# A change to a kernel

A Trainium2 kernel in raw Bass. Each change is traced through the code before it is run; then its result is given, and at the end why.

## The inputs

From the reference program:

~~~python
kernel_name = 'mk_conv_preact_d2_conv_nchw1024_r2_dc38d5'
_drawn_inputs = setup_inputs
def setup_inputs(seed: int=0):
    np.random.seed(seed)
    _w = jnp.asarray
    def _rec_inputs():
        import jax
        import jax.numpy as jnp
        _gk = jax.random.key(seed)
        x = -0.000125 + 0.9999 * jax.random.normal(jax.random.fold_in(_gk, 1), (8, 512, 32, 32), jnp.float32)
        return x
    x = _rec_inputs()
    def _L0_conv_setup():
        import jax, jax.numpy as jnp
        import numpy as np
        CS = 5
        PAD = CS // 2
        EPS = 1e-12
        key = jax.random.key(seed)
        k1, k2, k3 = jax.random.split(key, 3)
        B, C, H, W = (8, 512, 32, 32)
        OC, INC = (512, C + CS * CS)
        feature = jax.random.normal(k1, (B, C, H, W), dtype=jnp.float32)
        conv_w = jax.random.normal(k2, (OC, INC), dtype=jnp.float32) * 0.02
        conv_b = jax.random.normal(k3, (OC,), dtype=jnp.float32) * 0.02
        return {'feature': feature, 'conv_w': conv_w, 'conv_b': conv_b}
    _L0_conv_all = _L0_conv_setup()
    _L0_conv_in = {k: v for k, v in _L0_conv_all.items() if k in ('conv_w', 'conv_b')}
    del _L0_conv_all
    def _L1_conv_setup():
        import jax, jax.numpy as jnp
        import numpy as np
        K = 5
        PAD = K // 2
        EPS = 1e-12
        key = jax.random.key(seed)
        k1, k2, k3 = jax.random.split(key, 3)
        b, c, h, w = (8, 512, 32, 32)
        out_ch = 512
        feature = jax.random.normal(k1, (b, c, h, w), dtype=jnp.float32)
        conv_w = jax.random.normal(k2, (out_ch, c + K * K), dtype=jnp.float32) * 0.02
        conv_b = jax.random.normal(k3, (out_ch,), dtype=jnp.float32) * 0.02
        return {'feature': feature, 'conv_w': conv_w, 'conv_b': conv_b}
    _L1_conv_all = _L1_conv_setup()
    _L1_conv_in = {k: v for k, v in _L1_conv_all.items() if k in ('conv_w', 'conv_b')}
    del _L1_conv_all
    return {'x': x, 'L0_conv_conv_w': _L0_conv_in['conv_w'], 'L0_conv_conv_b': _L0_conv_in['conv_b'], 'L1_conv_conv_w': _L1_conv_in['conv_w'], 'L1_conv_conv_b': _L1_conv_in['conv_b']}
def setup_inputs(seed=0):
    import zlib
    import numpy as np
    out = dict(_drawn_inputs(seed))
    spreads = {}
    factors = {'L0_conv_conv_b': 4.569, 'L1_conv_conv_b': 4.788}
    for name, (base, spread) in spreads.items():
        noise = np.random.default_rng([zlib.crc32(name.encode()), seed]).standard_normal(out[name].shape)
        drawn = base * np.exp(spread * noise) if base else spread * noise
        out[name] = jnp.asarray(drawn.astype(out[name].dtype))
    for name, factor in factors.items():
        out[name] = (out[name] * factor).astype(out[name].dtype)
    return out
~~~

## The kernel

This version passes the check below. Parts that the changes do not touch are left out, as marked.

~~~python
from contextlib import ExitStack
import concourse.bass as bass
from concourse import mybir
ALU = mybir.AluOpType
ACT = mybir.ActivationFunctionType
AX = mybir.AxisListType
F32 = mybir.dt.float32
F16 = mybir.dt.float16
I32 = mybir.dt.int32
P = 128
HALF = 512
BATCHES, LAYERS = 8, 2
UNITS = BATCHES * LAYERS
TEAM = 4
RING = 4
XRING = 5
V_SCALE = 256.0
W_SCALE = 1024.0
def unit_layer(u):
    return u // TEAM % LAYERS
def unit_batch(u):
    return u // (LAYERS * TEAM) * TEAM + u % TEAM
ORDER = [(unit_layer(u), unit_batch(u)) for u in range(UNITS)]
assert sorted(ORDER) == [(l, b) for l in range(LAYERS) for b in range(BATCHES)]
def build(nc, x, w0, b0, w1, b1, out):
    B, C, HI, WI = x.shape
    PIX = HI * WI
    KT = C // P
    CI = w0.shape[1]
    S = 5
    R = S // 2
    NS = S * S
    GROUP = C // 32
    TR, TC = 8, 16
    DOWN, ACROSS = HI // TR, WI // TC
    BLOCKS = DOWN * ACROSS
    BR, BC = TR + 2 * R, TC + 2 * R
    BAND = BR * BC
    PAIRS = DOWN
# ... lines 40 to 44 left out
    RN_ROW = NS
    BACK = NS + 1
    NROWS = BACK + NS
    HALVES = 2
    FOLD = BLOCKS // HALVES
    H_PART = 64
# ... lines 51 to 59 left out
    ROWS_SZ = (NS + 1) * PSZ + S * A_PITCH
    WL_PITCH = BLOCKS * BAND + 4
    HL_PITCH = TC * (WL_PITCH + 1) - BC
# ... lines 63 to 68 stand in the diff
    biases = (b0, b1)
    x_v = x.rearrange("b (t p) h w -> b p t (h w)", p=P)
    out_v = out.rearrange("b (t p) h w -> b p t (h w)", p=P)
    ctx = ExitStack()
    with ctx:
        def sb(name, shape, dt):
            return ctx.enter_context(nc.sbuf_tensor(name, shape, dt))
        def ps(name, shape, dt):
            return ctx.enter_context(nc.psum_tensor(name, shape, dt))
        def sem(name):
            return ctx.enter_context(nc.semaphore(name))
        band_dram = nc.dram_tensor("band_dram", (2, GSZ), F32)
        rows_dram = nc.dram_tensor("rows_dram", (2, ROWS_SZ), F32)
        xs = sb("xs", [P, XRING, KT, PIX], F32)
        opnd = sb("opnd", [P, RING, 2, KT, PIX], F16)
        wh = sb("wh", [P, LAYERS, KT, C], F16)
        strips = sb("strips", [P, KT, ACROSS, HI * TC], F16)
        whh = sb("whh", [P, LAYERS, KT, C], F16)
        wl = sb("wl", [P, LAYERS, KT, C], F16)
        wvol = sb("wvol", [P, LAYERS, C], F16)
        vol = sb("vol", [P, 2, PIX], F16)
        v2 = sb("v2", [P, 2, PIX], F32)
# ... lines 91 to 100 left out
        act_out = sb("act_out", [P, 2, HALF], F32)
        ident = sb("ident", [P, P], F32)
        avg = sb("avg", [P, P], F32)
        stats = sb("stats", [P, KT, 2, BN], F32)
        mv = sb("mv", [P, KT, 2], F32)
        gmv = sb("gmv", [P, KT, 2], F32)
# ... lines 107 to 117 left out
        wmax = sb("wmax", [P, LAYERS, KT], F32)
        wup = sb("wup", [P, LAYERS, KT], F32)
        wdown = sb("wdown", [P, LAYERS, KT], F32)
        bias = sb("bias", [P, LAYERS, KT], F32)
# ... lines 122 to 136 stand in the diff
        w_low = sem("w_low")
        bn_step = sem("bn_step")
        group_avg = sem("group_avg")
        gn_step = sem("gn_step")
        gn_root = sem("gn_root")
        high = sem("high")
        twice = sem("twice")
        low = sem("low")
        stripped = sem("stripped")
        gram = sem("gram")
        band_sb = sem("band_sb")
# ... lines 148 to 152 left out
        rows_a = sem("rows_a")
# ... lines 154 to 156 left out
        corr_step = sem("corr_step")
        vol_in = sem("vol_in")
        conv = sem("conv")
        relu = sem("relu")
        x_sum = sem("x_sum")
        CONSTS = 10
        BN_STEPS = KT + KT + 2
        GN_STEPS = 11
        RN_STEPS = 8
# ... lines 166 to 172 stand in the diff
            if value > 0:
                eng.wait_ge(s, value)
        def ring_slot(b):
            return b % XRING
        def valid(u):
            return 0 <= u < UNITS
        def image(a):
            return a.rearrange("p (h w) -> p h w", w=WI)
        def framed(a):
            return a.rearrange("p (h w) -> p h w", w=PW)
        def held_rows(p):
            return max(p * TR - R, 0), min((p + 1) * TR + R, HI)
        def gram_at(u, p):
# ... lines 186 to 205 stand in the diff
            arrived = mirror_in if k >= EARLY else first_mirror_in
            base = k % 2 * ROWS_SZ
            run = QRUN - 2 * R
            rn_row = base + RN_ROW * PSZ
# ... lines 210 to 235 left out
        @block.sync
        def _(sp):
            def load(b):
# ... lines 239 to 247 stand in the diff
                    for t in tiles:
                        sp.wait_ge(x_sum, GROUPS * u + 2 * t + 2)
                        sp.dma_start(out_v[b, :, t, :], xs[:, ring_slot(b), t, :]).then_inc(x_out[t], 16)
            def tiles_in(u):
                b = unit_batch(u) + XRING if valid(u) and unit_layer(u) == 1 else BATCHES
                if b < BATCHES:
                    for t in range(KT):
                        sp.wait_ge(x_out[t], 16 * (b - XRING + 1))
                        sp.dma_start(xs[:, ring_slot(b), t, :], x_v[b, :, t, :]).then_inc(x_in[ring_slot(b)][t], 16)
            def band_through_dram(k):
# ... lines 258 to 265 left out
                for h in range(HALVES):
                    src = bass.AP(band_dram, q * GSZ + h * FOLD * BAND,
                                  [[WL_PITCH + 1, P], [BAND, FOLD], [1, REACH]])
                    sp.dma_start(skew[:, h:BLOCKS:HALVES, :], src).then_inc(skew_in, 16)
            def rows_to_dram(k):
                sp.wait_ge(rows_a, k + 1)
                wait(sp, corr_step, CORR_STEPS * (k - 1))
                base = k % 2 * ROWS_SZ
                for h in range(HALVES):
                    top = base + h * HALF_PSZ
                    at, n = h * H_PART, slice(h * (FRAME - HALF_PSZ), h * (FRAME - HALF_PSZ) + HALF_PSZ)
                    sp.dma_start(bass.AP(rows_dram, top, [[PSZ, NS + 1], [1, HALF_PSZ]]),
# ... lines 278 to 308 stand in the diff
        def _(pool):
            pool.memset(avg[:, :], 1.0 / GROUP).then_inc(const_step, 1)
            pool.memset(ident[:, :], 0.0).then_inc(const_step, 1)
            pool.wait_ge(const_step, 2)
            avg_v = avg[:, :].rearrange("p (g c) -> p g c", c=GROUP)
            pool.affine_select(out=avg_v, in_=avg_v, compare_op=ALU.is_ge, fill=0.0, base=0,
# ... lines 315 to 323 left out
            pool.memset(band[:, :, :], 0.0).then_inc(const_step, 1)
            pool.memset(vol[:, :, :], 0.0).then_inc(const_step, 1)
            pool.memset(wvol[:, :, :], 0.0).then_inc(const_step, 1)
# ... lines 327 to 334 stand in the diff
                    pool.wait_ge(w_high, W_HIGHS * l + t + 1)
                    pool.tensor_scalar(whh[:, l, t, :], wh[:, l, t, :], 0.5, 1.0, ALU.mult, ALU.mult
                                       ).then_inc(w_half, 1)
# ... lines 338 to 369 stand in the diff
                c0 = 0 if c == 0 else WI - HELD
                at = c * HALF // 2
# ... lines 372 to 388 stand in the diff
                if p == 0:
                    pe.wait_ge(high, KT * (u + 1))
# ... lines 391 to 406 stand in the diff
                for m in range(KT):
                    cols = slice(n * P, (n + 1) * P) if n < KT else slice(C, CI)
                    last = pe.transpose(bank[0:cols.stop - cols.start, m * P:(m + 1) * P],
                                        w_raw[l][:, m, cols], ident[:, :])
# ... lines 411 to 479 stand in the diff
                    job = group_of(k, j)
                    if job is None:
# ... lines 482 to 494 stand in the diff
            act.activation(carrier[:, 0:1], ident[:, 0:1], ACT.Sqrt)
            def high_weights(l, n):
# ... lines 497 to 502 stand in the diff
                                   ).then_inc(w_high, 1)
            def deviations(u):
                act.wait_ge(gn_step, GN_STEPS * u + 4)
                act.activation(gstd[:, :], gvar[:, :], ACT.Sqrt).then_inc(gn_root, 1)
            def norm_tile(u, t):
                if t == 0:
                    act.wait_ge(gn_step, GN_STEPS * (u + 1))
# ... lines 510 to 517 stand in the diff
                if p == 0:
                    wait(act, band_out, 16 * PAIRS * u)
                r0, r1 = held_rows(p)
                bp, gp = band[:, p, :], gram_at(u, p)
                dst = bass.AP(bp.tensor, bp.offset + (r0 - (p * TR - R)) * BC + R,
                              [list(bp.ap[0]), [BAND - R, ACROSS], [BC, r1 - r0], [1, HELD]])
                src = bass.AP(gp.tensor, gp.offset,
                              [list(gp.ap[0]), [HALF // 2, ACROSS], [HELD, r1 - r0], [1, HELD]])
                act.activation(dst, src, ACT.Copy).then_inc(band_sb, 1)
            def lengths(u):
                act.wait_ge(rn_step, RN_STEPS * u + 1)
                act.activation(nrm[:, :], nsq[:, :], ACT.Sqrt).then_inc(rn_root, 1)
            def rows_out_of_psum(u):
# ... lines 531 to 594 stand in the diff
                    if valid(k + 1):
                        deviations(k + 1)
                    band_out_of_psum(k, 1)
                    if valid(k + 1):
                        norm_tile(k + 1, 0)
                    band_out_of_psum(k, 2)
                    band_out_of_psum(k, 3)
                    if valid(k + 1):
                        double_tile(k + 1, 0)
# ... lines 604 to 610 stand in the diff
                        double_tile(k + 1, j + 1)
                    if j == NORM_AT and valid(k):
                        lengths(k)
                    if j == TURN_AT and valid(k):
# ... lines 615 to 621 stand in the diff
                b = unit_batch(u)
                if unit_layer(u) == 0:
                    dve.wait_ge(x_in[ring_slot(b)][t], 16 * (b // XRING + 1))
                else:
                    dve.wait_ge(x_sum, GROUPS * (u - TEAM) + 2 * t + 2)
                for h in range(2):
                    last = dve.bn_stats(stats[:, t, h, :], xs[:, ring_slot(b), t, h * HALF:(h + 1) * HALF])
                last.then_inc(bn_step, 1)
            def stats_done(u):
                base = BN_STEPS * u
                wait(dve, group_avg, u)
                dve.wait_ge(bn_step, base + KT)
                for t in range(KT):
                    dve.bn_aggr(mv[:, t, :], stats[:, t, :, :].rearrange("p h s -> p (h s)")).then_inc(bn_step, 1)
                dve.wait_ge(bn_step, base + 2 * KT)
                dve.tensor_tensor(gtmp[:, :], mv[:, :, 0], mv[:, :, 0], ALU.mult).then_inc(bn_step, 1)
                dve.wait_ge(bn_step, base + 2 * KT + 1)
                dve.tensor_tensor(mv[:, :, 1], mv[:, :, 1], gtmp[:, :], ALU.add).then_inc(bn_step, 1)
# ... lines 640 to 646 stand in the diff
                dve.wait_ge(gn_step, base + 2)
                dve.tensor_tensor(gvar[:, :], gmv[:, :, 1], gtmp[:, :], ALU.subtract).then_inc(gn_step, 1)
                dve.wait_ge(gn_step, base + 3)
                dve.tensor_scalar(gvar[:, :], gvar[:, :], 0.0, 1e-5, ALU.max, ALU.add).then_inc(gn_step, 1)
                dve.wait_ge(gn_root, u + 1)
                dve.reciprocal(grs[:, :], gstd[:, :]).then_inc(gn_step, 1)
                dve.wait_ge(gn_step, base + 5)
                dve.tensor_tensor(gtmp[:, :], grs[:, :], grs[:, :], ALU.mult).then_inc(gn_step, 1)
# ... lines 655 to 660 left out
                dve.scalar_tensor_tensor(out=affine[:, 0, 0, :], in0=grs[:, :], scalar=V_SCALE, in1=gtmp[:, :],
                                         op0=ALU.mult, op1=ALU.mult).then_inc(gn_step, 1)
                dve.wait_ge(gn_step, base + 9)
                dve.scalar_tensor_tensor(out=affine[:, 0, 1, :], in0=gmv[:, :, 0], scalar=-1.0,
                                         in1=affine[:, 0, 0, :], op0=ALU.mult, op1=ALU.mult).then_inc(gn_step, 1)
                dve.wait_ge(gn_step, base + 10)
                dve.tensor_scalar(affine[:, 1, :, :], affine[:, 0, :, :], 2.0, None, ALU.mult).then_inc(gn_step, 1)
            def low_tile(u, t):
# ... lines 669 to 675 stand in the diff
                dve.tensor_copy(strips[:, t, :, :].rearrange("p c (h w) -> p c h w", w=TC),
                                opnd[:, u % RING, 0, t, :].rearrange("p (h c w) -> p c h w", c=ACROSS, w=TC)
                                ).then_inc(stripped, 1)
            def correlation(k):
                base = CORR_STEPS * k
                o, m, far, near = (framed(a[:, :])[:, :, 0:WI] for a in (own, mirror, rn_far, rn_own))
                total = image(corr[:, :])
                wait_views(dve, k)
                dve.tensor_tensor(m, m, near, ALU.mult).then_inc(corr_step, 1)
                dve.tensor_tensor(o, o, far, ALU.mult).then_inc(corr_step, 1)
                dve.wait_ge(corr_step, base + 2)
                dve.tensor_tensor(total, o, m, ALU.add).then_inc(corr_step, 1)
                dve.wait_ge(corr_step, base + 3)
                wait(dve, vol_in, 16 * VOL_PARTS * k)
                dve.tensor_scalar(corr_h[:, 0, :], corr[:, :], V_SCALE / 2, None, ALU.mult).then_inc(corr_step, 1)
                dve.wait_ge(corr_step, base + 4)
                dve.scalar_tensor_tensor(out=corr_h[:, 1, :], in0=corr[:, :], scalar=V_SCALE / 2,
                                         in1=corr_h[:, 0, :], op0=ALU.mult, op1=ALU.subtract).then_inc(corr_step, 1)
            def neighbours(k):
                base = RN_STEPS * k
# ... lines 696 to 708 left out
                dve.tensor_tensor(nbr[:, :, RN_ROW], rn0[:, :], rtmp[:, :], ALU.mult).then_inc(rn_step, 1)
                dve.wait_ge(rn_step, base + 6)
                sk, n = skew[:, :, :], nbr[:, :, :]
                scale = bass.AP(n.tensor, n.offset + RN_ROW, [list(n.ap[0]), [H_PART, BLOCKS], [0, S], [0, S]])
                for at, first, step_ in ((0, 0, 1), (BACK, REACH - 1, -1)):
                    src = bass.AP(sk.tensor, sk.offset + first,
                                  [list(sk.ap[0]), [REACH, BLOCKS], [step_, S], [step_ * BC, S]])
                    dst = bass.AP(n.tensor, n.offset + at, [list(n.ap[0]), [H_PART, BLOCKS], [S, S], [1, S]])
# ... lines 717 to 735 stand in the diff
                    dve.tensor_tensor(wl[:, l, n, :], w_turned_at(l, n), wh[:, l, n, :], ALU.subtract
                                      ).then_inc(w_low, 1)
                    return
                dve.wait_ge(w_high, W_HIGHS * (l + 1))
                dve.tensor_tensor(wvol[64:64 + NS, l, :], w_turned_at(l, n)[0:NS, :], wvol[0:NS, l, :],
                                  ALU.subtract).then_inc(w_low, 1)
            def added(u, g):
                m, n = g // 2, g % 2
# ... lines 744 to 765 stand in the diff
            for t in range(KT):
# ... lines 767 to 808 stand in the diff
                if valid(k + 1):
                    for t in range(2):
                        low_tile(k + 1, t)
                        strip_tile(k + 1, t)
# ... lines 813 to 819 stand in the diff
                    if j in (1, 2) and valid(k + 1):
                        low_tile(k + 1, j + 1)
                    if valid(k + 1):
                        for t in {1: (2,), 3: (3,)}.get(j, ()):
                            strip_tile(k + 1, t)
# ... lines 825 to 837 stand in the diff
    import concourse.bacc as _bacc
    from concourse import mybir as _mybir
# ... lines 840 to 851 left out
~~~

## The check

Each version is built for the chip and then run in the instruction-level simulator with its race detector on. The run must end, and the outputs must be finite and agree with the reference within bounds. A version can fail by a data race, a semaphore race, a deadlock, NaN or inf, wrong values, a read of memory that it has not written, or a refusal by the build. The simulator fills memory that was never written with NaN and refuses most reads of bytes that still belong to an earlier tile.

## Change 1, to the kernel above

~~~diff
--- before.py
+++ after.py
@@ -63,6 +63,7 @@
     GSZ = TR * HL_PITCH + TC
     HELD = TC + R
     GROUPS = 2 * KT
+    BANKS = 5
     BN = 6
     assert (B, UNITS) == (BATCHES, B * LAYERS) and BAND * 2 <= HALF and ACROSS == 2 and TR * TC == P
     weights = (w0, w1)
@@ -122,15 +123,17 @@
         w_raw = [a[:, 0:KT * CI].rearrange("p (t n) -> p t n", t=KT) for a in (
             opnd[:, RING - 1, :, :, :].rearrange("p a t n -> p (a t n)").bitcast(F32),
             xs[:, XRING - 1, :, :].rearrange("p t n -> p (t n)"))]
-        conv_ps = ps("conv_ps", [P, 4, HALF], F32)
+        conv_ps = ps("conv_ps", [P, BANKS, HALF], F32)
         gram_ps = ps("gram_ps", [P, 2, HALF], F32)
-        turn_ps = ps("turn_ps", [P, 2, HALF], F32)
+        turn_ps = ps("turn_ps", [P, HALF], F32)
         const_step = sem("const_step")
-        w_in = [sem(f"w_in{l}") for l in range(LAYERS)]
+        w_in = [[sem(f"w_in{l}_{m}") for m in range(KT)] for l in range(LAYERS)]
+        bias_in = [sem(f"bias_in{l}") for l in range(LAYERS)]
         x_in = [[sem(f"x_in{q}_{t}") for t in range(KT)] for q in range(XRING)]
         x_out = [sem(f"x_out{t}") for t in range(KT)]
         w_step = sem("w_step")
         w_scaled = sem("w_scaled")
+        w_scaled_act = sem("w_scaled_act")
         w_turned = sem("w_turned")
         w_high = sem("w_high")
         w_half = sem("w_half")
@@ -166,7 +169,7 @@
         CORR_STEPS = 5
         VOL_PARTS = 3
         VIEWS = 3 + QUARTERS
-        W_STEPS = 5
+        W_STEPS = KT + 5
         W_HIGHS = KT + 2
         W_LOWS = KT + 1
         def wait(eng, s, value):
@@ -186,20 +189,26 @@
             return conv_ps[:, p, :] if u == 0 else gram_ps[:, p % 2, :]
         def w_turned_at(l, n):
             if l == 0:
-                return gram_ps[:, n, :] if n < 2 else conv_ps[:, n - 2, :]
+                return gram_ps[:, n, :] if n < 2 else conv_ps[:, 6 - n, :]
             return gram_ps[:, n % 2, :]
+        def v2_at(u, t):
+            return xs[:, TEAM - 1, t - 2, :] if u < 2 and t >= 2 else v2[:, t % 2, :]
+        def v2_free(u, t):
+            if u < 2:
+                return KT * (u - 1) + t + 1
+            return KT + t + 1 if u == 2 and t < 2 else KT * u + t - 1
         STEADY = 3
-        SLOTS = UNITS + 2
-        TURN_AT = 6
+        SLOTS = UNITS + 1
+        TURN_AT = 5
         NORM_AT = 2
-        W1_MAX_SLOT, W1_SLOT, W1_AT = 3, 4, 3
+        W1_MAX_SLOT, W1_SLOT, W1_AT = 2, 3, 2
         V2_ON_POOL = (0, 1, 2)
-        HOLD = 1
         EARLY = 2
-        W_ON_POOL = (range(KT), range(KT))
+        def first_group(k):
+            return min(max(7 * k - 1, GROUPS * (k - 1)), GROUPS * UNITS)
         def group_of(k, j):
-            u = k - 2 if j < 4 else k - 1
-            return (u, (j + 4) % GROUPS) if valid(u) and u > 0 else None
+            i = first_group(k) + j
+            return divmod(i, GROUPS) if i < first_group(k + 1) else None
         def views_from_dram(eng, k):
             eng.wait_ge(rows_out, 64 * (k + 1))
             wait(eng, corr_step, CORR_STEPS * k)
@@ -239,9 +248,11 @@
                 for t in range(KT):
                     sp.dma_start(xs[:, ring_slot(b), t, :], x_v[b, :, t, :]).then_inc(x_in[ring_slot(b)][t], 16)
             def load_weights(l):
-                sp.dma_start(w_raw[l], weights[l].rearrange("(t p) c -> p t c", p=P)).then_inc(w_in[l], 16)
+                for m in range(KT):
+                    sp.dma_start(w_raw[l][:, m, :], weights[l][m * P:(m + 1) * P, :]).then_inc(w_in[l][m], 16)
+            def load_bias(l):
                 with nc.allow_non_contiguous_dma(reason="512 bias values, once"):
-                    sp.dma_start(bias[:, l, :], biases[l].rearrange("(t p) -> p t", p=P)).then_inc(w_in[l], 16)
+                    sp.dma_start(bias[:, l, :], biases[l].rearrange("(t p) -> p t", p=P)).then_inc(bias_in[l], 16)
             def tiles_out(u, tiles):
                 if valid(u) and unit_layer(u) == 1:
                     b = unit_batch(u)
@@ -278,31 +289,35 @@
                                  rows[at:at + NS + 1, n]).then_inc(rows_out, 16)
                     sp.dma_start(bass.AP(rows_dram, top + (NS + 1) * PSZ, [[A_PITCH, S], [B_PITCH, S], [1, HALF_PSZ]]),
                                  rows[at + BACK:at + NROWS, n]).then_inc(rows_out, 16)
+            load_weights(0)
             load(0)
-            load_weights(0)
+            load_bias(0)
             load(1)
+            load(2)
+            load_bias(1)
+            load_weights(1)
             band_through_dram(0)
-            load(2)
             rows_to_dram(0)
             views_from_dram(sp, 0)
+            sp.wait_ge(low, 2 * KT)
+            load(TEAM - 1)
             band_through_dram(1)
-            load(3)
             rows_to_dram(1)
             views_from_dram(sp, 1)
             band_through_dram(2)
-            load_weights(1)
             rows_to_dram(2)
             for k in range(STEADY, SLOTS):
-                tiles_out(k - 2, (0, 1))
+                tiles_out(k - 2, (1, 2, 3))
                 if valid(k):
                     band_through_dram(k)
-                tiles_out(k - 2, (2, 3))
+                tiles_out(k - 1, (0,))
                 tiles_in(k - 2)
                 if k == W1_SLOT:
                     sp.wait_ge(w_turned, LAYERS * (KT + 1))
                     load(TEAM)
                 if valid(k):
                     rows_to_dram(k)
+            tiles_out(UNITS - 1, (1, 2, 3))
             for t in range(KT):
                 sp.wait_ge(x_out[t], 16 * BATCHES)
         @block.gpsimd
@@ -327,8 +342,8 @@
             pool.memset(nbr[:, :, NROWS:H_PART], 0.0).then_inc(const_step, 1)
             def scaled_weights(l):
                 pool.wait_ge(w_step, W_STEPS * (l + 1))
-                for m in W_ON_POOL[l]:
-                    pool.tensor_scalar(w_raw[l][:, m, :], w_raw[l][:, m, :], wup[:, l, m:m + 1], W_SCALE,
+                for m in range(KT if l else 2):
+                    pool.tensor_scalar(w_raw[l][:, m, :], w_raw[l][:, m, :], wup[:, l, m:m + 1], 1.0,
                                        ALU.mult, ALU.mult).then_inc(w_scaled, 1)
             def half_weights(l):
                 for t in range(KT):
@@ -338,32 +353,31 @@
             def double_tiles(u, tiles):
                 pool.wait_ge(gn_step, GN_STEPS * (u + 1))
                 for t in tiles:
-                    wait(pool, low, KT * u + t - 1)
-                    pool.tensor_scalar(v2[:, t % 2, :], xs[:, ring_slot(unit_batch(u)), t, :],
+                    wait(pool, low, v2_free(u, t))
+                    pool.tensor_scalar(v2_at(u, t), xs[:, ring_slot(unit_batch(u)), t, :],
                                        affine[:, 1, 0, t:t + 1], affine[:, 1, 1, t:t + 1], ALU.mult, ALU.add
                                        ).then_inc(twice, 1)
+            scaled_weights(0)
             double_tiles(0, range(KT))
-            scaled_weights(0)
-            half_weights(0)
             double_tiles(1, range(KT))
             volume_in(pool, 0)
             double_tiles(2, range(KT))
             volume_in(pool, 1)
             for k in range(EARLY, UNITS):
+                if k == W1_MAX_SLOT:
+                    scaled_weights(1)
                 if k == W1_SLOT:
                     half_weights(1)
                 views_from_dram(pool, k)
-                if k == W1_MAX_SLOT:
-                    scaled_weights(1)
                 volume_in(pool, k)
         @block.tensor
         def _(pe):
             pe.wait_ge(const_step, CONSTS)
             def average(u):
                 pe.wait_ge(bn_step, BN_STEPS * (u + 1))
-                if u > 0:
-                    pe.wait_ge(gn_step, GN_STEPS * (u - 1) + 1)
-                pe.matmul(turn_ps[:, 1, 0:2 * KT], avg[:, :], mv[:, :, :].rearrange("p t s -> p (t s)"),
+                if u > 1:
+                    pe.wait_ge(rows_a, u - 1)
+                pe.matmul(turn_ps[:, 0:2 * KT], avg[:, :], mv[:, :, :].rearrange("p t s -> p (t s)"),
                           start=True, stop=True).then_inc(group_avg, 1)
             def product(u, p, c, t, part):
                 r0, r1 = held_rows(p)
@@ -372,17 +386,18 @@
                 return pe.matmul(gram_at(u, p)[:, at:at + HELD * (r1 - r0)],
                                  strips[:, t, c, p * P:(p + 1) * P],
                                  image(opnd[:, u % RING, part, t, :])[:, r0:r1, c0:c0 + HELD],
-                                 start=(t == 0 and part == 0 and (u > 0 or c == 0)),
-                                 stop=(t == KT - 1 and part == 1 and (u > 0 or c == 1)))
-            def first_products():
+                                 start=(t == 0 and part == 0 and (u > 1 or c == 0)),
+                                 stop=(t == KT - 1 and part == 1 and (u > 1 or c == 1)))
+            def first_products(u, pairs):
+                wait(pe, band_sb, PAIRS * (u - 1) + pairs[-1] + 1)
                 for t in range(KT):
-                    pe.wait_ge(high, t + 1)
-                    pe.wait_ge(stripped, t + 1)
-                    pe.wait_ge(low, t + 1)
-                    for p in range(PAIRS):
+                    pe.wait_ge(high, KT * u + t + 1)
+                    pe.wait_ge(stripped, KT * u + t + 1)
+                    pe.wait_ge(low, KT * u + t + 1)
+                    for p in pairs:
                         for c in range(ACROSS):
                             for part in range(2):
-                                last = product(0, p, c, t, part)
+                                last = product(u, p, c, t, part)
                         if t == KT - 1:
                             last.then_inc(gram, 1)
             def products(u, p):
@@ -391,16 +406,17 @@
                     pe.wait_ge(low, KT * (u + 1))
                     pe.wait_ge(stripped, KT * (u + 1))
                 pe.wait_ge(band_sb, PAIRS * u + p - 1)
+                if u == W1_SLOT + 1:
+                    pe.wait_ge(w_low, W_LOWS * LAYERS)
                 for c in range(ACROSS):
                     for t in range(KT):
                         for part in range(2):
                             last = product(u, p, c, t, part)
                 last.then_inc(gram, 1)
             def turn_weights(l, n):
-                pe.wait_ge(w_scaled, KT * (l + 1))
+                pe.wait_ge(w_scaled_act, 2)
+                pe.wait_ge(w_scaled, KT * l + 2)
                 bank = w_turned_at(l, n)
-                if l == 0 and n >= 2:
-                    pe.wait_ge(band_sb, n - 1)
                 if l == 1:
                     pe.wait_ge(band_sb, PAIRS * (W1_SLOT + 1))
                     pe.wait_ge(w_low, W_LOWS + max(n - 1, 0))
@@ -411,69 +427,79 @@
                 last.then_inc(w_turned, 1)
             def turn(u):
                 pe.wait_ge(rn_step, RN_STEPS * (u + 1))
-                wait(pe, rows_a, u)
+                pe.wait_ge(gn_step, GN_STEPS * min(u + 1, UNITS - 1) + 1)
                 both = nbr[:, :, :].rearrange("p (i h) n -> p i (h n)", h=HALVES)
                 for i in range(FOLD):
                     at = i % ACROSS * TC
-                    last = pe.transpose(image(turn_ps[0:H_PART + NROWS, 0, :])[:, i // ACROSS * TR:(i // ACROSS + 1) * TR,
+                    last = pe.transpose(image(turn_ps[0:H_PART + NROWS, :])[:, i // ACROSS * TR:(i // ACROSS + 1) * TR,
                                                                               at:at + TC],
                                         both[:, i, 0:H_PART + NROWS], ident[:, :])
                 last.then_inc(turned, 1)
             def channels(u, g):
                 l, m, n = unit_layer(u), g // 2, g % 2
-                wait(pe, relu, GROUPS * u + g - 3)
+                i = GROUPS * u + g
+                wait(pe, relu, i + 1 - BANKS)
                 for t in range(KT):
                     for w, part in ((wh, 0), (wl, 0), (whh, 1)):
-                        pe.matmul(conv_ps[:, g % 4, :], w[:, l, t, m * P:(m + 1) * P],
+                        pe.matmul(conv_ps[:, i % BANKS, :], w[:, l, t, m * P:(m + 1) * P],
                                   opnd[:, u % RING, part, t, n * HALF:(n + 1) * HALF],
                                   start=(t == 0 and w is wh), stop=False)
             def volume(u, g):
                 l, m, n = unit_layer(u), g // 2, g % 2
                 if g == 0:
                     pe.wait_ge(vol_in, 16 * VOL_PARTS * (u + 1))
-                pe.matmul(conv_ps[:, g % 4, :], wvol[0:96, l, m * P:(m + 1) * P],
+                pe.matmul(conv_ps[:, (GROUPS * u + g) % BANKS, :], wvol[0:96, l, m * P:(m + 1) * P],
                           vol[0:96, u % 2, n * HALF:(n + 1) * HALF], start=False, stop=True).then_inc(conv, 1)
-            average(0)
-            first_products()
+            def whole_group(u, g):
+                channels(u, g)
+                if g >= BANKS:
+                    volume(u, g)
+                if g == BANKS - 1:
+                    for h in range(BANKS):
+                        volume(u, h)
             for n in range(KT + 1):
                 turn_weights(0, n)
+            average(0)
+            pe.wait_ge(w_high, W_HIGHS)
+            pe.wait_ge(w_low, W_LOWS)
+            pe.wait_ge(w_half, KT)
+            first_products(0, range(PAIRS))
+            for g in range(2):
+                channels(0, g)
             average(1)
-            pe.wait_ge(w_half, KT)
-            pe.wait_ge(w_low, KT)
-            channels(0, 0)
-            turn(0)
-            channels(0, 1)
-            pe.wait_ge(w_low, W_LOWS)
             for g in range(2, 4):
                 channels(0, g)
-            for p in range(PAIRS):
-                products(1, p)
+            turn(0)
+            channels(0, 4)
+            for pairs in (range(2), range(2, PAIRS)):
+                first_products(1, pairs)
+            for g in range(BANKS):
+                volume(0, g)
+            whole_group(0, 5)
             average(2)
-            for g in range(4):
-                volume(0, g)
-            for g in range(4, GROUPS):
-                channels(0, g)
-                volume(0, g)
+            for g in range(6, GROUPS):
+                whole_group(0, g)
+            channels(1, 0)
             turn(1)
+            for g in range(1, 4):
+                channels(1, g)
             for p in range(PAIRS):
                 products(2, p)
                 if p == 1:
                     average(3)
+            for g in range(4, GROUPS):
+                whole_group(1, g)
+            turn(2)
             for g in range(4):
-                channels(1, g)
-            for g in range(4):
-                volume(1, g)
-            turn(2)
+                whole_group(2, g)
             for k in range(STEADY, SLOTS):
                 if valid(k):
-                    if k == W1_SLOT + 1:
-                        pe.wait_ge(w_low, W_LOWS * LAYERS)
                     for p in range(PAIRS):
                         products(k, p)
                         if p == 1 and valid(k + 1):
                             average(k + 1)
                 for j in range(GROUPS):
-                    if k == W1_SLOT and j >= W1_AT:
+                    if k == W1_SLOT and W1_AT <= j <= W1_AT + KT:
                         turn_weights(1, j - W1_AT)
                     if j == TURN_AT and valid(k):
                         turn(k)
@@ -482,13 +508,9 @@
                         continue
                     u, g = job
                     if u == TEAM and g == 0:
+                        pe.wait_ge(w_low, W_LOWS * LAYERS)
                         pe.wait_ge(w_half, KT * LAYERS)
-                    channels(u, g)
-                    if g == HOLD:
-                        for h in range(HOLD):
-                            volume(u, h)
-                    if g >= HOLD:
-                        volume(u, g)
+                    whole_group(u, g)
         @block.scalar
         def _(act):
             act.wait_ge(const_step, CONSTS)
@@ -497,6 +519,8 @@
                 act.wait_ge(w_turned, (KT + 1) * l + n + 1)
                 if n < KT:
                     act.activation(wh[:, l, n, :], w_turned_at(l, n), ACT.Copy).then_inc(w_high, 1)
+                    if l == 0:
+                        act.activation(whh[:, l, n, :], w_turned_at(l, n), ACT.Copy, scale=0.5).then_inc(w_half, 1)
                     return
                 for at in (0, 32):
                     act.activation(wvol[at:at + NS, l, :], w_turned_at(l, n)[0:NS, :], ACT.Copy
@@ -510,8 +534,8 @@
                 act.activation(opnd[:, u % RING, 0, t, :], xs[:, ring_slot(unit_batch(u)), t, :], ACT.Identity,
                                bias=affine[:, 0, 1, t:t + 1], scale=affine[:, 0, 0, t:t + 1]).then_inc(high, 1)
             def double_tile(u, t):
-                wait(act, low, KT * u + t - 1)
-                act.activation(v2[:, t % 2, :], xs[:, ring_slot(unit_batch(u)), t, :], ACT.Identity,
+                wait(act, low, v2_free(u, t))
+                act.activation(v2_at(u, t), xs[:, ring_slot(unit_batch(u)), t, :], ACT.Identity,
                                bias=affine[:, 1, 1, t:t + 1], scale=affine[:, 1, 0, t:t + 1]).then_inc(twice, 1)
             def band_out_of_psum(u, p):
                 act.wait_ge(gram, PAIRS * u + p + 1)
@@ -531,64 +555,63 @@
                 act.wait_ge(turned, u + 1)
                 wait(act, rows_out, 64 * u)
                 act.activation(framed(rows[:, :])[:, R:R + HI // HALVES, R:R + WI],
-                               image(turn_ps[0:H_PART + NROWS, 0, :]), ACT.Copy).then_inc(rows_a, 1)
+                               image(turn_ps[0:H_PART + NROWS, :]), ACT.Copy).then_inc(rows_a, 1)
             def rectified(u, g):
                 l, m = unit_layer(u), g // 2
+                if g == 0:
+                    act.wait_ge(bias_in[l], 16)
                 act.wait_ge(conv, GROUPS * u + g + 1)
                 wait(act, x_sum, GROUPS * u + g - 1)
-                act.activation(act_out[:, g % 2, :], conv_ps[:, g % 4, :], ACT.Relu,
+                act.activation(act_out[:, g % 2, :], conv_ps[:, (GROUPS * u + g) % BANKS, :], ACT.Relu,
                                bias=bias[:, l, m:m + 1], scale=wdown[:, l, m:m + 1]).then_inc(relu, 1)
+            act.wait_ge(w_step, W_STEPS)
+            for m in range(2, KT):
+                act.activation(w_raw[0][:, m, :], w_raw[0][:, m, :], ACT.Copy, scale=wup[:, 0, m:m + 1]
+                               ).then_inc(w_scaled_act, 1)
+            for n in range(KT + 1):
+                high_weights(0, n)
             deviations(0)
             for t in range(KT):
                 norm_tile(0, t)
             for p in range(PAIRS):
                 band_out_of_psum(0, p)
-            for n in range(KT + 1):
-                high_weights(0, n)
             deviations(1)
             norm_tile(1, 0)
             lengths(0)
-            norm_tile(1, 1)
+            for t in range(1, KT):
+                norm_tile(1, t)
             rows_out_of_psum(0)
-            for t in range(2, KT):
-                norm_tile(1, t)
-            band_out_of_psum(1, 0)
-            band_out_of_psum(1, 1)
+            for p in range(PAIRS):
+                band_out_of_psum(1, p)
+            for g in range(6):
+                rectified(0, g)
             deviations(2)
-            band_out_of_psum(1, 2)
-            norm_tile(2, 0)
-            band_out_of_psum(1, 3)
-            for g in range(2):
-                rectified(0, g)
-            norm_tile(2, 1)
-            for g in range(2, 4):
-                rectified(0, g)
-            norm_tile(2, 2)
+            for t in range(KT):
+                norm_tile(2, t)
+                if t < 2:
+                    rectified(0, 6 + t)
             lengths(1)
-            rectified(0, 4)
-            norm_tile(2, 3)
-            for g in range(5, GROUPS - 1):
-                rectified(0, g)
             rows_out_of_psum(1)
-            rectified(0, GROUPS - 1)
             band_out_of_psum(2, 0)
+            band_out_of_psum(2, 1)
             deviations(3)
-            band_out_of_psum(2, 1)
             norm_tile(3, 0)
             band_out_of_psum(2, 2)
             double_tile(3, 0)
             band_out_of_psum(2, 3)
+            for g in range(5):
+                rectified(1, g)
             norm_tile(3, 1)
             double_tile(3, 1)
+            rectified(1, 5)
             lengths(2)
-            for t in range(2, KT):
-                norm_tile(3, t)
-                double_tile(3, t)
-            for g in range(2):
-                rectified(1, g)
+            norm_tile(3, 2)
+            double_tile(3, 2)
+            rectified(1, 6)
+            norm_tile(3, 3)
+            double_tile(3, 3)
+            rectified(1, 7)
             rows_out_of_psum(2)
-            for g in range(2, 4):
-                rectified(1, g)
             for k in range(STEADY, SLOTS):
                 if valid(k):
                     band_out_of_psum(k, 0)
@@ -604,7 +627,7 @@
                         norm_tile(k + 1, 1)
                         double_tile(k + 1, 1)
                 for j in range(GROUPS):
-                    if k == W1_SLOT and j >= W1_AT:
+                    if k == W1_SLOT and W1_AT <= j <= W1_AT + KT:
                         high_weights(1, j - W1_AT)
                     if j in (1, 2) and valid(k + 1):
                         norm_tile(k + 1, j + 1)
@@ -615,7 +638,12 @@
                         rows_out_of_psum(k)
                     job = group_of(k, j)
                     if job is not None:
-                        rectified(*job)
+                        u, g = job
+                        if g >= BANKS:
+                            rectified(u, g)
+                        if g == BANKS - 1:
+                            for h in range(BANKS):
+                                rectified(u, h)
         @block.vector
         def _(dve):
             def stats_tile(u, t):
@@ -640,7 +668,7 @@
             def unit_affine(u):
                 base = GN_STEPS * u
                 dve.wait_ge(group_avg, u + 1)
-                dve.tensor_copy(gmv[:, :, :].rearrange("p t s -> p (t s)"), turn_ps[:, 1, 0:2 * KT]
+                dve.tensor_copy(gmv[:, :, :].rearrange("p t s -> p (t s)"), turn_ps[:, 0:2 * KT]
                                 ).then_inc(gn_step, 1)
                 dve.wait_ge(gn_step, base + 1)
                 dve.tensor_tensor(gtmp[:, :], gmv[:, :, 0], gmv[:, :, 0], ALU.mult).then_inc(gn_step, 1)
@@ -669,7 +697,7 @@
                 dve.wait_ge(high, KT * u + t + 1)
                 dve.wait_ge(twice, KT * u + t + 1)
                 dve.scalar_tensor_tensor(out=opnd[:, u % RING, 1, t, :], in0=opnd[:, u % RING, 0, t, :], scalar=-2.0,
-                                         in1=v2[:, t % 2, :], op0=ALU.mult, op1=ALU.add).then_inc(low, 1)
+                                         in1=v2_at(u, t), op0=ALU.mult, op1=ALU.add).then_inc(low, 1)
             def strip_tile(u, t):
                 wait(dve, gram, PAIRS * u)
                 dve.wait_ge(high, KT * u + t + 1)
@@ -717,19 +745,21 @@
                     dve.tensor_tensor(dst, src, scale, ALU.mult).then_inc(rn_step, 1)
             def scale_weights(l):
                 base = W_STEPS * l
-                dve.wait_ge(w_in[l], 32)
-                dve.tensor_reduce(wmax[:, l, :], w_raw[l], AX.X, ALU.max, apply_absolute_value=True
-                                  ).then_inc(w_step, 1)
-                dve.wait_ge(w_step, base + 1)
+                for m in range(KT):
+                    dve.wait_ge(w_in[l][m], 16)
+                    dve.tensor_reduce(wmax[:, l, m:m + 1], w_raw[l][:, m, :], AX.X, ALU.max,
+                                      apply_absolute_value=True).then_inc(w_step, 1)
+                dve.wait_ge(w_step, base + KT)
                 dve.tensor_scalar(wmax[:, l, :], wmax[:, l, :], 2.0 ** -100, 2.0 ** 100, ALU.max, ALU.min
                                   ).then_inc(w_step, 1)
-                dve.wait_ge(w_step, base + 2)
+                dve.wait_ge(w_step, base + KT + 1)
                 bits = wmax[:, l, :].bitcast(I32)
                 dve.tensor_scalar(bits, bits, 0x7F800000, None, ALU.bitwise_and).then_inc(w_step, 1)
-                dve.wait_ge(w_step, base + 3)
+                dve.wait_ge(w_step, base + KT + 2)
+                dve.tensor_scalar(wmax[:, l, :], wmax[:, l, :], 1.0 / W_SCALE, None, ALU.mult).then_inc(w_step, 1)
+                dve.wait_ge(w_step, base + KT + 3)
                 dve.reciprocal(wup[:, l, :], wmax[:, l, :]).then_inc(w_step, 1)
-                dve.tensor_scalar(wdown[:, l, :], wmax[:, l, :], 1.0 / (W_SCALE * V_SCALE), None, ALU.mult
-                                  ).then_inc(w_step, 1)
+                dve.tensor_scalar(wdown[:, l, :], wmax[:, l, :], 1.0 / V_SCALE, None, ALU.mult).then_inc(w_step, 1)
             def low_weights(l, n):
                 if n < KT:
                     dve.wait_ge(w_high, W_HIGHS * l + n + 1)
@@ -744,22 +774,26 @@
                 xt = xs[:, ring_slot(unit_batch(u)), m, n * HALF:(n + 1) * HALF]
                 dve.wait_ge(relu, GROUPS * u + g + 1)
                 dve.tensor_tensor(xt, xt, act_out[:, g % 2, :], ALU.add).then_inc(x_sum, 1)
-            for t in range(KT):
-                stats_tile(0, t)
+            scale_weights(0)
+            stats_tile(0, 0)
+            stats_tile(0, 1)
+            low_weights(0, 0)
+            low_weights(0, 1)
+            stats_tile(0, 2)
+            stats_tile(0, 3)
             stats_done(0)
+            low_weights(0, 2)
             unit_affine(0)
+            low_weights(0, 3)
+            low_weights(0, KT)
             for t in range(KT):
                 strip_tile(0, t)
                 low_tile(0, t)
-            scale_weights(0)
             for t in range(KT):
                 stats_tile(1, t)
             stats_done(1)
-            for n in range(KT):
-                low_weights(0, n)
             unit_affine(1)
             neighbours(0)
-            low_weights(0, KT)
             for t in range(KT):
                 strip_tile(1, t)
                 low_tile(1, t)
@@ -767,42 +801,42 @@
                 stats_tile(2, t)
             stats_done(2)
             correlation(0)
+            for g in range(5):
+                added(0, g)
             unit_affine(2)
-            strip_tile(2, 0)
-            low_tile(2, 0)
-            for g in range(2):
+            neighbours(1)
+            for t in range(KT):
+                strip_tile(2, t)
+                low_tile(2, t)
+                if t == 1:
+                    added(0, 5)
+            for g in range(6, GROUPS):
                 added(0, g)
-            strip_tile(2, 1)
-            low_tile(2, 1)
-            for g in range(2, 4):
-                added(0, g)
-            strip_tile(2, 2)
-            low_tile(2, 2)
-            neighbours(1)
-            added(0, 4)
-            strip_tile(2, 3)
-            low_tile(2, 3)
             for t in range(KT):
                 stats_tile(3, t)
-                if t == 1:
-                    for g in range(5, 7):
-                        added(0, g)
             stats_done(3)
-            added(0, 7)
+            correlation(1)
+            scale_weights(1)
             unit_affine(3)
+            for g in range(3):
+                added(1, g)
+            strip_tile(3, 0)
             low_tile(3, 0)
+            for g in range(3, 5):
+                added(1, g)
+            neighbours(2)
+            strip_tile(3, 1)
             low_tile(3, 1)
-            correlation(1)
-            neighbours(2)
+            added(1, 5)
+            strip_tile(3, 2)
             low_tile(3, 2)
+            added(1, 6)
+            strip_tile(3, 3)
             low_tile(3, 3)
-            for t in range(KT):
-                strip_tile(3, t)
+            added(1, 7)
             for t in range(KT):
                 stats_tile(4, t)
             stats_done(4)
-            for g in range(4):
-                added(1, g)
             for k in range(STEADY, SLOTS):
                 if valid(k + 1):
                     unit_affine(k + 1)
@@ -813,7 +847,7 @@
                 if valid(k - 1):
                     correlation(k - 1)
                 for j in range(GROUPS):
-                    if k == W1_SLOT and j >= W1_AT:
+                    if k == W1_SLOT and W1_AT <= j <= W1_AT + KT:
                         low_weights(1, j - W1_AT)
                     if j == NORM_AT and valid(k):
                         neighbours(k)
@@ -825,13 +859,16 @@
                     if valid(k + 2):
                         for t in {4: (0, 1), 5: (2,), 6: (3,)}.get(j, ()):
                             stats_tile(k + 2, t)
-                        if j == 7:
+                        if j == 6:
                             stats_done(k + 2)
                     job = group_of(k, j)
                     if job is not None:
-                        added(*job)
-                if k == W1_MAX_SLOT:
-                    scale_weights(1)
+                        u, g = job
+                        if g >= BANKS:
+                            added(u, g)
+                        if g == BANKS - 1:
+                            for h in range(BANKS):
+                                added(u, h)
 _INS = ['x', 'L0_conv_conv_w', 'L0_conv_conv_b', 'L1_conv_conv_w', 'L1_conv_conv_b']
 def kernel(**inputs):
     import numpy as _np
~~~

### Trace

1. The hunks, in order.
 - Constants: `BANKS = 5`; `conv_ps` 4 to 5 banks; `turn_ps` 2 to 1 bank.
 - Semaphores: `w_in` per tile; new `bias_in` and `w_scaled_act`; `W_STEPS = KT + 5`.
 - `w_turned_at` maps n=2,3,4 to conv banks 4,3,2. New `v2_at`/`v2_free` put the tiles t=2,3 of units 0 and 1 in `xs[:, 3, 0..1]`.
 - Schedule: `SLOTS`, `TURN_AT`, W1 slots, `first_group`, `group_of`.
 - sync: the load order, per-tile weight loads, a late `load(TEAM - 1)`, moved `tiles_out`.
 - Pool: scaling of two tiles, `v2_free`. PE: `average` and `turn` share one bank, `first_products` for two units, `whole_group`.
 - ACT and DVE: reordered prologues, groups 0-4 deferred.

2. PSUM space. conv 5 + gram 2 + turn 1 = 8 banks of 2 KiB, the whole of PSUM. It fits exactly, as the old 4+2+2 did.

3. `group_of`. `first_group(k) = min(max(7k-1, 8(k-1)), 128)`. k=3: 20; k=4: 27; k=5: 34; k=6: 41; k=7: 48; k=8: max(55,56)=56; k=16: 120; k=17: 128. Slot 3 gives 20..26, that is (2,4)..(3,2), seven jobs. The prologue emits (2,0..3) on PE, ending at 19, so the count is continuous. Slots run 3..16, so the last job is 127. ACT and DVE hold back g<5 until g=4; their prologues finish (1,7), so slot 3 j=0 with (2,4) issues 0..4 of unit 2. That is consistent. Slot 7 has 48..55, unit 6 whole; slot 8 has unit 7.

4. `conv_ps` banks go by i%5, with `relu >= i-4`. i=0..4 need none. i=5 waits relu 1 and reuses bank 0. At unit 0, PE does g0..4, `first_products(1)`, the five volumes, then group 5. For unit 1: channels i=8..11, later 12. `whole_group(1,4)` does i=12 and volumes 0..4, then 5. i=12 waits relu 8, unit 0 complete, which depends on nothing in unit 1.

5. Does the first unit's gram collide with conv banks? `gram_at(0,p)` is `conv_ps[:, p]`, banks 0..3, and layer-0 turns use gram 0,1 and conv 4,3,2. PE waits `w_high` W_HIGHS=6, `w_low` 5 and `w_half` 4 before `first_products(0)`. All three readers of the turned banks are done. Then `channels(0,0)` writes bank 0 after gram(0,0), with i=0 giving no relu wait; `band_out_of_psum(0,0)` on ACT reads bank 0. Which wait orders it? `channels` prints only `wait(pe, relu, i + 1 - BANKS)`, that is relu >= -4, skipped.

6. Search for another wait before `channels(0, 0)`. After `first_products(0, range(PAIRS))` comes `for g in range(2): channels(0, g)` at once. `first_products` opens with `wait(pe, band_sb, PAIRS*(u-1)+pairs[-1]+1)`: for u=0 that is -4+4=0, skipped. But `gram_at` shows only its return line, and its condition is `conv_ps[:, p, :] if u == 0`. So bank 0 gets gram p=0, and ACT copies it only after `gram >= 1`, while PE's next instruction overwrites bank 0 with `start=True`.

7. Did the old code close this? Before, `turn_weights(0, n)` with n>=2 waited `band_sb` n-1 up to 3, for banks 0..2, and `average(1)`, `w_half`, `w_low` KT came next. `low_weights(0,n)` followed `w_high`, whose ACT instructions stood after all four `band_out_of_psum(0, p)`, so all four copies were ordered. The new order puts weights first, so `w_high`, `w_low` and `w_half` no longer carry that. The removed lines `if l == 0 and n >= 2: pe.wait_ge(band_sb, n - 1)` go with it.

8. Does an operand wait order it otherwise? `channels(0,0)` reads wh, wl, whh and opnd of unit 0, all awaited earlier. Could ACT's copy finish before in practice? The last matmuls of t=3 run p=0,1,2,3 with `gram` raised after each p. Each p has 2 columns x 2 parts, four matmuls of `HELD*(r1-r0)` = 18 x 10 or 12 = 180 to 216 columns, so p=1..3 take twelve matmuls, about 1 µs warm. ACT's copy of p=0 covers 360 elements, roughly 0.5 µs; p=1 holds 432 elements. Bank 1 is overwritten by `channels(0,1)` after 12 matmuls of 512 columns, about 2.6 µs. So timing may keep the reads ahead, yet no semaphore does.

9. Does a semaphore nonetheless imply it for later banks? `average(1)` waits `bn_step` 20, from DVE's `stats_done(1)`, not from ACT. So `channels(0,2)` and `(0,3)` are also unordered against `band_out_of_psum(0,2)` and `(0,3)`. `turn(0)` does wait `rn_step`, after the skew and hence `band_sb`, but only for bank 4. The Trainium skill's PSUM page says the hardware neither arbitrates nor stalls, and software must guard each bank by semaphore. A race detector that works from order rather than time sees PE's write against ACT's read.

10. The v2 alias. Units 0 and 1 put t=2,3 in `xs[:, 3, 0/1]`, and `load(3)` waits `low >= 2*KT` = 8. `v2_free(1,2)` = 3, so low(0,2) is done before reuse; `v2_free(2,0)` = 5, after low(1,0); `v2_free(2,2)` = 16+... = 8+1 = 9, low(2,0). `v2_free(3,0)` = 11 = low(2,2). These close. `w_raw[1]` is `xs[:, 4]`, separate.

11. `w_raw[0]` lies in `opnd[:, 3]`, first rewritten by unit 3, far later than the turns. `w_scaled` at l=0 reaches 2, at l=1 reaches 6: `KT*l + 2` matches. `w_step` counts: 4 reduces, clamp, mask, scale, reciprocal, wdown = 9 = KT+5. Good.

12. `turn_ps` shared. `average(u)` waits `rows_a >= u-1`, meaning row copy u-2 is done; `turn(u)` waits `gn_step` of `unit_affine(u+1)`, step 1, so the average is read. `average(1)` precedes `turn(0)`, and `average(2)` waits rows_a 1 after `turn(0)`. `average(0)` to `average(1)`: `bn_step` for unit 1 follows `unit_affine(0)` on DVE, whose later in-order steps waited on `gn_step`. That closes.

13. Forecast. Buffer aliases, counts and the shared turn bank hold. The uncovered place is `conv_ps[:, 0..3]`: ACT's band copies for unit 0 against PE's `channels(0, 0..3)`, whose order lived in the weight turns that moved ahead. It is met early, before any output, and depends on no schedule for being unordered, so a data race is the expected first failure.

Verdict before the run: it fails with a data race (chance of passing: 10 in 100).

### Result

The version failed with a data race.

~~~text
PsumBankConflict: PSUM bank conflict (core 0): DVE READ(gram_ps) and the earlier Activation READ(gram_ps) both use PSUM bank 5, partitions 0-31, and nothing orders them: the earlier instruction is Activation instruction #5 and engine DVE is only synchronized with Activation instructions through #4.
Prior Instruction I-3933 : ACT Activation out=[dt.float16@whh_set:[[4096, 128], [1, 512]]] in=[dt.float32@gram_ps_set:[[1024, 128], [1, 512]], 0, 0.5, 0] func=ActivationFunctionType.Copy  update:S[w_half]++1
Current Instruction I-4819 : DVE TensorTensor wait:S[w_high]>=1 out=[dt.float16@wl_set:[[4096, 128], [1, 512]]] in=[dt.float32@gram_ps_set:[[1024, 128], [1, 512]], dt.float16@wh_set:[[4096, 128], [1, 512]]] op=AluOpType.subtract  update:S[w_low]++1
~~~

## Trying a fix

DVE's `low_weights(0, 0)` reads `gram_ps` bank 5 after `w_high` 1, while ACT's added `whh` copy, instruction #5, still reads it; `w_high` covers ACT only through #4. DVE must also await `w_half`, n + 1 for layer 0. Steps 5 to 9 found another missing bank wait, before `channels(0, 0..3)`. Likewise `first_products(1, (2, 3))` reuses `gram_ps` after `band_sb` 4 where 6 is due. One schedule fault follows. `rectified(0, 7)` needs `x_sum` 6, so `added(0, 5)`, but DVE puts that behind `neighbours(1)`, which likely waits for `lengths(1)`, behind `rectified(0, 7)`. And `tiles_out(k - 1, (0,))` now raises `x_out[0]` before `tiles_in(k - 2)` waits on it. Waits at the users and two reorderings suffice.

~~~diff
--- before.py
+++ after.py
@@ -311,6 +311,6 @@
                 if valid(k):
                     band_through_dram(k)
+                tiles_in(k - 2)
                 tiles_out(k - 1, (0,))
-                tiles_in(k - 2)
                 if k == W1_SLOT:
                     sp.wait_ge(w_turned, LAYERS * (KT + 1))
@@ -390,5 +390,6 @@
                                  stop=(t == KT - 1 and part == 1 and (u > 1 or c == 1)))
             def first_products(u, pairs):
-                wait(pe, band_sb, PAIRS * (u - 1) + pairs[-1] + 1)
+                if u > 0:
+                    pe.wait_ge(band_sb, PAIRS * u + pairs[-1] - 1)
                 for t in range(KT):
                     pe.wait_ge(high, KT * u + t + 1)
@@ -440,4 +441,6 @@
                 i = GROUPS * u + g
                 wait(pe, relu, i + 1 - BANKS)
+                if u == 0 and g < PAIRS:
+                    pe.wait_ge(band_sb, g + 1)
                 for t in range(KT):
                     for w, part in ((wh, 0), (wl, 0), (whh, 1)):
@@ -764,4 +767,6 @@
                 if n < KT:
                     dve.wait_ge(w_high, W_HIGHS * l + n + 1)
+                    if l == 0:
+                        dve.wait_ge(w_half, n + 1)
                     dve.tensor_tensor(wl[:, l, n, :], w_turned_at(l, n), wh[:, l, n, :], ALU.subtract
                                       ).then_inc(w_low, 1)
@@ -805,10 +810,9 @@
                 added(0, g)
             unit_affine(2)
+            added(0, 5)
             neighbours(1)
             for t in range(KT):
                 strip_tile(2, t)
                 low_tile(2, t)
-                if t == 1:
-                    added(0, 5)
             for g in range(6, GROUPS):
                 added(0, g)
~~~

`w_half` n + 1 covers ACT's second read, the `whh` copy, of each layer-0 bank with n < KT, and the two `band_sb` waits cover the band copies. ACT issues those copies without needing the PE work behind the waits, so no cycle is expected. `added(0, 5)` needs `relu` 6, which ACT reaches before `deviations(2)`. No space or total count changes. The remaining risk is a further ordering fault in the rewritten prologue or in left-out lines such as `volume_in`. Chance of passing: 72 in 100.

The patched version passed the check.

The run confirms that the five hunks together pass; none was tested alone, and the patched version was not run on a chip. It cures the reported fault. It gives up the overlap of DVE's layer-0 subtract with ACT's `whh` copy out of the same bank, and of each of the first four PE groups with the band copy out of its own bank. By the printed code, issuing the `whh` copy before the `wh` copy would also cure the reported fault, since `w_high` would then stand after both reads; that was not run. The deadlock rests partly on left-out lines of `neighbours`, as the try's "likely" grants.

## Why change 1 failed

The Trainium skill's PSUM page gives the deciding rule: two engines on one bank and quadrant collide, reads against reads included. By that page, overlapping ScalarE and VectorE reads raise `PSUM_COLLISION` and mostly return wrong data; whether these two overlap in time on a chip was not tested. Before the change, Pool made `whh` from `wh`, so every ACT read of a turned bank carried `w_high`.

The trace in hindsight. The outcome was reached by a wrong cause. Step 5 came nearest: "All three readers of the turned banks are done" holds for PE, but the readers were never tested against each other.

Step 13 is false in "The uncovered place is `conv_ps[:, 0..3]`": `gram_ps` bank 0 was uncovered too and is met earlier. Step 10 prints "16+..." where `KT*u` is 8; its final 9 is right. Step 4's "which depends on nothing in unit 1" is too wide: ACT issues `rectified(0, g)` only after `norm_tile(1, t)` and `band_out_of_psum(1, p)`, though PE issues those unit 1 products before i=12.

The race of steps 5 to 9 follows from the printed code but is not reported by the message. The patched version adds the missing wait, and its pass does not settle whether the detector would have reported the race. Step 6 works out the `band_sb` wait of `first_products` for u=0 only. For u=1 the trace never tests it, nor the prologue's wait cycles or the new order of stores on `x_out[0]`.

To carry over. When a change gives one engine a second read of a PSUM bank after the increment another engine waits on, check that the wait also covers the second read; on a shared bank and quadrant even two reads need an order.
